# A change to a kernel

A Trainium2 kernel in raw Bass. Each change is traced through the code before it is run; then its result is given, and at the end why.

## The inputs

The reference program's inputs, by name, type and shape:

~~~text
L0_attn_x: float32 [8, 512, 256]
L0_attn_wq: float32 [256, 256]
L0_attn_wk: float32 [256, 256]
L0_attn_wv: float32 [256, 256]
L0_attn_wo: float32 [256, 256]
L0_ffn_router_w: float32 [64, 256]
L0_ffn_w_gate: float32 [64, 256, 192]
L0_ffn_w_up: float32 [64, 256, 192]
L0_ffn_w_down: float32 [64, 192, 256]
L0_ffn_ws_gate_up: float32 [256, 384]
L0_ffn_ws_down: float32 [192, 256]
L1_attn_Wq: float32 [512, 256]
L1_attn_Wkv_down: float32 [64, 256]
L1_attn_Wk_up: float32 [512, 64]
L1_attn_Wv_up: float32 [512, 64]
L1_attn_Wo: float32 [256, 512]
L1_ffn_Wq: float32 [256, 512]
L1_ffn_Wk: float32 [256, 512]
L1_ffn_Ws: float32 [256, 40]
L1_ffn_Wd: float32 [256, 40]
L1_ffn_Wv: float32 [5, 256, 64]
L1_ffn_Wo: float32 [5, 64, 256]
~~~

## The kernel

This version passes the check below. Parts that the changes do not touch are left out, as marked.

~~~python
from contextlib import ExitStack
import numpy as np
import concourse.bass as bass
from concourse import mybir
F32 = mybir.dt.float32
F32R = mybir.dt.float32r
BF16 = mybir.dt.bfloat16
I32 = mybir.dt.int32
U32 = mybir.dt.uint32
ALU = mybir.AluOpType
ACT = mybir.ActivationFunctionType
AX = mybir.AxisListType.X
P = 128
B, N, D = 8, 512, 256
T = B * N
NT = N // P
DC = D // P
EPS = 1e-5
H0, DH0 = 16, 16
GH = 4
NG = H0 // GH
QV = DH0 + 2
SL = 64
RING = 2 * GH
CLAMP = 1e-6
SURE = 1e-3
E, K, F, CAP = 64, 8, 192, 128
FC = F - P
ROW = D + E
SLOTS = E * CAP
LOW = -3.0e38
H1, DH1, R1 = 8, 64, 64
C1 = H1 * DH1 // P
SE, SEL = 5, 2
SV = SE * DH1
class Tally:
    def __init__(self, sem):
        self.sem, self.n, self.turn, self.per, self.first = sem, 0, None, 0, 0
    def add(self, n=1, back=0):
        self.n += n
        v = self.n - back
        return v if self.turn is None else self.turn * self.per + v
    def enter(self, turn, per):
        self.turn, self.per, self.first = turn, per, self.n
    def leave(self, turns):
        assert self.n - self.first == self.per, (str(self.sem), self.n - self.first, self.per)
        self.turn, self.n = None, self.first + turns * self.per
class View:
    def __init__(self, sems, per, turns):
        self.sems, self.per, self.turns = sems, per, turns
        self.t, self.turn, self.value = {}, None, None
    def tally(self, name):
        if name not in self.t:
            self.t[name] = Tally(self.sems[name.split("/")[0]])
            if self.turn is not None:
                self.t[name].enter(self.turn, self.per[name.split("/")[0]])
        return self.t[name]
    def next(self, name, n=1):
        return self.tally(name).add(n)
    def due(self, name, lag, n=1):
        self.value = self.tally(name).add(n, back=lag)
        return not (isinstance(self.value, int) and self.value <= 0)
    def all_due(self, name):
        return self.due(name, 0, 0)
    def enter(self, turn):
        self.turn = turn
        for name, t in self.t.items():
            t.enter(turn, self.per[name.split("/")[0]])
    def leave(self):
        self.turn = None
        for t in self.t.values():
# ... lines 72 to 84 stand in the diff
TO_DVE = [
    (0, "late", "stats", 0, "after"), (0, "late", "take_group", 2, "before"), (0, "late", "place_group", 2, "before"),
    (0, "late", "norm", 0, "after"),
    (1, "early", "shared", 0, "before2"), (1, "early", "shared", 1, "before2"),
    (2, "early", "values", 0, "after"), (2, "early", "values", 1, "after"), (2, "late", "take_group", 3, "before"),
    (2, "late", "norms", 0, "after"), (2, "late", "place_group", 3, "before"), (2, "late", "clamp_sign", 0, "after"),
    (3, "early", "clamp_apply", 0, "after"), (3, "late", "output", 0, "before"), (3, "late", "output", 1, "before"),
    (3, "late", "stats2", 0, "before"),
    (4, "late", "take_group", 0, "this"), (4, "late", "split", 0, "after"), (4, "late", "split", 1, "after"),
    (4, "late", "place_group", 0, "this"), (4, "late", "norm2", 0, "before"),
    (5, "late", "split", 2, "after"), (5, "late", "logits", 0, "before"), (5, "late", "gate_up", 0, "before"),
    (5, "late", "gate_up", 1, "before"), (5, "late", "split", 3, "after"),
    (6, "early", "gate_up", 2, "before"), (6, "early", "gate_up", 3, "before"), (6, "late", "take_group", 1, "this"),
    (6, "late", "split", 4, "after"), (6, "late", "split", 5, "after"), (6, "late", "place_group", 1, "this"),
    (7, "early", "slots", 0, "before"), (7, "late", "split", 6, "after"), (7, "late", "split", 7, "after"),
    (7, "late", "weights", 0, "before"),
]
D_PRODUCTS = ("shared", "place_group", "values", "output", "clamp_sign", "clamp_apply", "logits", "gate_up", "slots")
D_COUNT = sum(t[2] in D_PRODUCTS for t in TO_DVE) + H0
A_COUNT = len(TO_ACT)
REFILLS = 2 * PAIRS
SCATTERS = NT * K // PAIRS
PER_BATCH = dict(
    x_in=16, res_in=16, var=1, rstd=1, xn=1, signs=1, clamps=1, work_d=D_COUNT, took_d=D_COUNT, work_a=A_COUNT - REFILLS,
    refill_in=REFILLS, took_a=A_COUNT, split=PAIRS, scores=2 * H0, scores_free=2 * H0, root=H0, w=H0,
    p=H0, pv=H0, o_sb=NG, ao=1, x1=1, var2=1, rstd2=1, xn2=1, mask=1, shifted=1, exps=1,
    weights=1, slots=1, scattered=16 * NT * K, gu=1, silu=1, hid=1, acc=1,
    xn2_out=16, weights_out=16, acc_out=16,
)
def stage_one(nc, sems, sb, ps, dram, cst, TIDF):
    x_b, xn_b, pw_b, acc_b, table = dram
    ident, strict, ones16, onesf, selq, mhalf = (cst[k] for k in ("ident", "strict", "ones16", "onesf", "selq", "mhalf"))
    wqkv, wo, wrt, wgu, wdn = (cst[k] for k in ("wqkv", "wo", "wrt", "wgu", "wdn"))
    eoff, dum, koff = cst["eoff"], cst["dum"], cst["koff"]
    XL = sb("XL", [P, NT, D])
    XT = sb("XT", [P, DC, N])
    QK = sb("QK", [P, 2, PAIRS, NT, 2, QV])
    SQ = sb("SQ", [P, 2, N])
    ST = sb("ST", [P, 2, 2, 2 * NT, SL])
    QT = sb("QT", [P, PAIRS, N], F32R)
    KT = sb("KT", [P, PAIRS, N], F32R)
    V = [sb(f"VAL{i}", [P, NT, H0, DH0 + 1]) for i in range(2)]
    TT = sb("TT", [P, RING, NT, N])
    SS = sb("SS", [P, GH, NT, N])
    OS = sb("OS", [P, N])
    AO = sb("AO", [P, NT, D])
    X1 = sb("X1", [P, NT, D])
    GU = sb("GU", [P, NT, 2 * F])
    LG = sb("LG", [P, NT, E])
    MM = sb("MM", [P, NT, E])
    MK = sb("MK", [P, NT, E])
    MKB = sb("MKB", [P, NT, E], BF16)
    LS = sb("LS", [P, NT, E])
    PW = sb("PW", [P, NT, E])
    V2 = sb("V2", [P, NT, E])
    CNT = sb("CNT", [P, E])
    M8 = sb("M8", [P, NT, K])
    K8 = sb("K8", [P, NT, K])
    KO = sb("KO", [P, NT * K])
    IDX = sb("IDX", [P, NT * K], U32)
    TID = sb("TID", [P, NT], U32)
    NR = sb("NR", [P, 2, PAIRS, NT, 2])
    AM = [sb(f"AM{i}", [P, 2, PAIRS, NT, 2]) for i in range(2)]
    RR = sb("RR", [P, 2, PAIRS, NT, 2])
    MX = sb("MX", [P, 2])
    MS = sb("MS", [2, 2])
    SLOW = sb("SLOW", [P, 2])
    SLOWI = [sb(f"SLOWI{i}", [P, 1], I32) for i in range(2)]
    RI = sb("RI", [P, NT, GH])
    stat = [sb(f"stat{i}", [P, NT, 6]) for i in range(2)]
    mv = [sb(f"mv{i}", [P, NT, 2]) for i in range(2)]
    var = [sb(f"var{i}", [P, NT]) for i in range(2)]
    rstd = [sb(f"rstd{i}", [P, NT]) for i in range(2)]
    sm = sb("sm", [P, NT, 2])
    SC = [ps(f"SC{i}", [P, 2, N]) for i in range(2)]
    OB = ps("OB", [P, N])
    WKD = [ps(f"WKD{i}", [P, N]) for i in range(2)]
    WKA = ps("WKA", [P, N])
    def flags(b):
        return dict(this=0 <= b < B, before=1 <= b <= B, after=-1 <= b < B - 1, before2=2 <= b <= B + 1)
    def pipeline(cycle, first=None, last=None):
        v = View(sems, {}, 1)
        v.items = 0
        if first:
            first(v)
        for b in range(-1, B + 2):
            for p in range(PAIRS):
                cycle(v, b, b % 2, p, **flags(b))
        if last:
            last(v)
    def a_slot(v, parts, par, p, slot, **of):
        for at, s, name, i, whose in TO_ACT:
            if at == p and s == slot and of[whose]:
                parts[name](v, i, par)
    def d_tasks(v, parts, par, p, when, **of):
        for at, w, name, i, whose in TO_DVE:
            if at == p and w in when and name in parts and of[whose]:
                parts[name](v, i, par)
# ... lines 183 to 186 left out
    with block as block:
        @block.sync
        def _(sp):
            def first(v):
                sp.dma_start(XL[:], x_b[0]).then_inc(sems["x_in"], 16)
            def cycle(v, b, par, p, this, before, after, before2):
                if p == 1 and before2:
# ... lines 194 to 202 left out
                    sp.dma_start(xn_b[b - 1], XL[:]).then_inc(sems["xn2_out"], 16)
                    v.tally("xn2_out").add(16)
                if p == 6:
                    if before:
                        if v.all_due("xn2_out"):
                            sp.wait_ge(sems["xn2_out"], v.value)
                        sp.wait_ge(sems["mask"], v.next("mask"))
                    elif after:
                        sp.wait_ge(sems["signs"], b + 2)
                    if after and (not isinstance(b, int) or b + 2 < B):
                        sp.dma_start(XL[:], x_b[b + 2]).then_inc(sems["x_in"], 16)
                if p == 7 and before:
                    sp.wait_ge(sems["weights"], v.next("weights"))
                    sp.dma_start(pw_b[b - 1], PW[:]).then_inc(sems["weights_out"], 16)
            def last(v):
                for name in ("acc_out", "xn2_out", "weights_out"):
                    sp.wait_ge(sems[name], 16 * B)
            pipeline(cycle, first, last)
        @block.tensor
        def _(pe):
            def item_d(v):
                if v.due("took_d", 2):
                    pe.wait_ge(sems["took_d"], v.value)
                return bank_d(v)
            def item_a(v):
                if v.due("took_a", 1):
                    pe.wait_ge(sems["took_a"], v.value)
                return WKA
            def turned_in(v):
                if v.all_due("took_a"):
                    pe.wait_ge(sems["took_a"], v.value)
            def transposes(v, src, c0, n=P):
                bank = item_a(v)
                for j in range(NT):
                    ins = pe.transpose(bank[0:n, j * P:(j + 1) * P], src[:, j, c0:c0 + n], ident[:])
                ins.then_inc(sems["work_a"], 1)
            def product(bank, j, w, n, c0=0):
                for c in range(DC):
                    ins = pe.matmul(bank[:, c0:c0 + n], XT[:, c, j * P:(j + 1) * P], w[:, c, :],
                                    start=(c == 0), stop=(c == DC - 1))
                return ins
            def turn(v, c, par):
                if c == 0:
                    pe.wait_ge(sems["xn"], v.next("xn"))
                transposes(v, XL, c * P)
            def project(v, j, par):
                turned_in(v)
                product(item_a(v), j, wqkv[:, :, 0:2 * D], 2 * D).then_inc(sems["work_a"], 1)
            def values(v, i, par):
                turned_in(v)
                bank = item_d(v)
                product(bank, 2 * i, wqkv[:, :, 2 * D:3 * D], D)
                product(bank, 2 * i + 1, wqkv[:, :, 2 * D:3 * D], D, D).then_inc(sems["work_d"], 1)
            def clamp_sign(v, i, par):
                pe.wait_ge(sems["signs"], v.next("signs"))
                pe.transpose(item_d(v)[0:2, 0:P], MX[:], ident[:]).then_inc(sems["work_d"], 1)
            def clamp_apply(v, i, par):
                pe.wait_ge(sems["clamps"], v.next("clamps"))
                pe.matmul(item_d(v)[:, 0:2], onesf[0:2, :], MS[:], start=True, stop=True).then_inc(sems["work_d"], 1)
            def refill(v, i, par):
                pair, side = i // 2, i % 2
                if side == 0:
                    pe.wait_ge(sems["split"], v.next("split"))
                bank = item_a(v)
                for j in range(NT):
                    ins = pe.transpose(bank[:, j * P:(j + 1) * P],
                                       ST[:, pair % 2, side, 2 * j:2 * j + 2, :].rearrange("p a b -> p (a b)"), ident[:])
                ins.then_inc(sems["refill_in"], 1)
            def scores(v, pair, r):
                h2, half = r // 2, r % 2
                lo, hi = SL * h2, SL * h2 + 3 * QV
                if v.due("scores_free", 2):
                    pe.wait_ge(sems["scores_free"], v.value)
                for m in range(2):
                    mt = 2 * half + m
                    ins = pe.matmul(SC[half][:, m, :], KT[lo:hi, pair, mt * P:(mt + 1) * P], QT[lo:hi, pair, :],
                                    start=True, stop=True)
                ins.then_inc(sems["scores"], 1)
            def query_norms(v, pair):
                for h2 in range(2):
# ... lines 283 to 298 stand in the diff
                bank = item_d(v)
                for j in range(NT):
                    ins = pe.transpose(bank[:, j * P:(j + 1) * P], OS[:, j * P:(j + 1) * P], ident[:])
                ins.then_inc(sems["work_d"], 1)
            def turn_ao(v, c, par):
                if c == 0:
                    pe.wait_ge(sems["ao"], v.next("ao"))
                transposes(v, AO, c * P)
            def output(v, i, par):
                turned_in(v)
                bank = item_d(v)
                product(bank, 2 * i, wo, D)
                product(bank, 2 * i + 1, wo, D, D).then_inc(sems["work_d"], 1)
            def turn2(v, c, par):
                if c == 0:
                    pe.wait_ge(sems["xn2"], v.next("xn2"))
                transposes(v, XL, c * P)
            def logits(v, i, par):
                turned_in(v)
                bank = item_d(v)
                for j in range(NT):
                    ins = product(bank, j, wrt, E, j * E)
                ins.then_inc(sems["work_d"], 1)
            def gate_up(v, j, par):
                product(item_d(v), j, wgu, 2 * F).then_inc(sems["work_d"], 1)
            def slots(v, i, par):
                pe.wait_ge(sems["mask"], v.next("mask"))
                bank = item_d(v)
                for j in range(NT + 1):
                    for i in range(min(j + 1, NT)):
                        ins = pe.matmul(bank[:, j * E:(j + 1) * E], strict[:] if i == j else ones16[:],
                                        MKB[:, i, :], start=(i == 0), stop=(i == min(j, NT - 1)))
                ins.then_inc(sems["work_d"], 1)
            def turn_hid(v, c, par):
                if c == 0:
                    pe.wait_ge(sems["hid"], v.next("hid"))
                transposes(v, GU, c * (F - P))
            def shared(v, i, par):
                turned_in(v)
                bank = item_d(v)
                for j in (2 * i, 2 * i + 1):
                    out = bank[:, D * (j % 2):D * (j % 2) + D]
                    pe.matmul(out, XT[:, 0, j * P:(j + 1) * P], wdn[:, 0, :], start=True, stop=False)
                    ins = pe.matmul(out, XT[P - FC:P, 1, j * P:(j + 1) * P], wdn[P - FC:P, 1, :], start=False, stop=True)
                ins.then_inc(sems["work_d"], 1)
            a_parts = dict(turn=turn, project=project, refill=refill, turn_ao=turn_ao, turn2=turn2, turn_hid=turn_hid)
            d_parts = dict(values=values, clamp_sign=clamp_sign, clamp_apply=clamp_apply, place_group=place_group,
                           output=output, logits=logits, gate_up=gate_up, slots=slots, shared=shared)
# ... lines 347 to 364 stand in the diff
                if follows:
                    scores(v, ahead, 1)
                a_slot(v, a_parts, par, p, 4, **of)
                d_tasks(v, d_parts, par, p, ("late",), **of)
                a_slot(v, a_parts, par, p, 5, **of)
                a_slot(v, a_parts, par, p, 6, **of)
                if follows:
                    query_norms(v, ahead)
            pipeline(cycle)
        @block.vector
        def _(dve):
            slow = [None, None]
            def stats_of(v, x, i, name):
                for j in range(NT):
                    dve.bn_stats(stat[i][:, j, :], x[:, j, :])
                dve.drain()
                for j in range(NT):
                    dve.bn_aggr(mv[i][:, j, :], stat[i][:, j, :])
                dve.drain()
                dve.tensor_scalar(var[i][:], mv[i][:, :, 1], EPS, None, ALU.add).then_inc(sems[name], 1)
            def normalise(v, out, x, i, name, ready):
                dve.wait_ge(sems[name], v.next(name))
                for j in range(NT):
                    ins = dve.tensor_scalar(out[:, j, :], x[:, j, :], mv[i][:, j, 0:1], rstd[i][:, j:j + 1],
                                            ALU.subtract, ALU.mult)
                ins.then_inc(sems[ready], 1)
            def stats(v, i, par):
                dve.wait_ge(sems["x_in"], v.next("x_in", 16))
                stats_of(v, XL, 0, "var")
            def norm(v, i, par):
                normalise(v, XL, XL, 0, "rstd", "xn")
            def values(v, i, par):
                dve.wait_ge(sems["work_d"], v.next("work_d"))
                bank = bank_d(v)
                dve.tensor_copy(V[1 - par][:, 2 * i:2 * i + 2, :, 0:DH0].rearrange("p j h d -> p (j h) d"),
                                bank[:].rearrange("p (g d) -> p g d", d=DH0)).then_inc(sems["took_d"], 1)
            def norms(v, i, par):
                for side in range(2):
                    qk = QK[:, side].rearrange("p q j h d -> p (q j h) d")[:, :, 0:DH0]
                    sq = SQ[:].rearrange("p a (g d) -> p (a g) d", d=DH0)
                    dve.tensor_tensor(sq, qk, qk, ALU.mult)
                    dve.drain()
                    dve.tensor_reduce(NR[:, side].rearrange("p q j h -> p (q j h)"), sq, AX, ALU.add)
                    dve.drain()
                am = AM[1 - par]
                dve.tensor_scalar(am[:], NR[:], -1.0, 1.0, ALU.mult, ALU.add)
                dve.drain()
                flat = am[:].rearrange("p s q j h -> p (s q j h)")
                dve.tensor_reduce(MX[:, 0:1], flat, AX, ALU.max)
                dve.tensor_reduce(MX[:, 1:2], flat, AX, ALU.min)
                dve.drain()
                dve.tensor_scalar(MX[:, 1:2], MX[:, 1:2], -1.0, None, ALU.mult).then_inc(sems["signs"], 1)
            def clamp_sign(v, i, par):
                dve.wait_ge(sems["work_d"], v.next("work_d"))
                bank = bank_d(v)
                dve.tensor_reduce(MS[:, 0:1], bank[0:2, 0:P], AX, ALU.max).then_inc(sems["took_d"], 1)
                dve.drain()
                dve.tensor_scalar(MS[:, 1:2], MS[:, 0:1], -SURE, None, ALU.is_gt)
                dve.drain()
                dve.tensor_copy(MS[:, 0:1], MS[:, 1:2]).then_inc(sems["clamps"], 1)
            def clamp_apply(v, i, par):
                am = AM[1 - par][:].rearrange("p s q j h -> p s (q j h)")
                nr, rr = (t[:].rearrange("p s q j h -> p s (q j h)") for t in (NR, RR))
                qk = QK[:].rearrange("p s q j h d -> p s (q j h) d")
                dve.wait_ge(sems["work_d"], v.next("work_d"))
                bank = bank_d(v)
                dve.tensor_scalar(SLOW[:], bank[:, 0:2], 1.5, None, ALU.is_gt).then_inc(sems["took_d"], 1)
                dve.drain()
                dve.tensor_scalar(SLOW[:, 1:2], SLOW[:, 0:1], -1.0, 1.0, ALU.mult, ALU.add)
                dve.tensor_copy(SLOWI[1 - par][:], SLOW[:, 0:1])
                dve.drain()
                dve.tensor_scalar(rr, am, SLOW[:, 1:2], SLOW[:, 0:1], ALU.mult, ALU.add)
                dve.drain()
                dve.reciprocal(rr, rr)
                dve.drain()
                dve.tensor_scalar(rr[:, 1], rr[:, 1], -4.0, None, ALU.mult)
                dve.drain()
                dve.tensor_tensor(qk[:, 0, :, DH0], nr[:, 0], rr[:, 0], ALU.mult)
                dve.tensor_copy(qk[:, 0, :, DH0 + 1], rr[:, 0])
                dve.tensor_scalar(qk[:, 1, :, DH0], rr[:, 1], -0.5, None, ALU.mult)
                dve.scalar_tensor_tensor(qk[:, 1, :, DH0 + 1], nr[:, 1], -0.5, rr[:, 1], ALU.mult, ALU.mult)
                flat = QK[:].rearrange("p s q j h d -> p (s q j h) d")[:, :, 0:DH0]
                dve.tensor_tensor(flat, flat, RR[:].rearrange("p s q j h -> p (s q j h)").unsqueeze(2)
                                  .to_broadcast([P, NT * 2 * H0, DH0]), ALU.mult)
                dve.drain()
            def split(v, pair, par):
                if v.due("refill_in", 4, 2):
                    dve.wait_ge(sems["refill_in"], v.value)
                q, k = (QK[:, side, pair].rearrange("p j h d -> p (j h) d") for side in range(2))
                q_st, k_st = (ST[:, pair % 2, side] for side in range(2))
# ... lines 455 to 461 left out
            def room(v, h2):
                if h2 == 0 and v.due("pv", RING, 2):
                    dve.wait_ge(sems["pv"], v.value)
                if h2 == 0 and v.due("w", GH, 2):
                    dve.wait_ge(sems["w"], v.value)
            def distances_slow(v, par, pair):
                dve.wait_ge(sems["work_d"], v.next("work_d", 2))
                for h2 in range(2):
                    dve.tensor_scalar(SQ[:, h2, :], bank_d(v)[:], -1.0, 1.0, ALU.mult, ALU.add).then_inc(sems["took_d"], 1)
                dve.drain()
                for h2 in range(2):
                    h = 2 * pair + h2
                    tt, ss = TT[:, h % RING], SS[:, h % GH]
                    room(v, h2)
                    for half in range(2):
                        dve.wait_ge(sems["scores"], v.next("scores"))
                        for m in range(2):
                            mt = 2 * half + m
                            dve.tensor_scalar(ss[:, mt, :], SQ[:, h2, :], AM[par][:, 1, pair, mt, h2:h2 + 1], CLAMP,
                                              ALU.mult, ALU.max)
                            dve.drain()
                            dve.reciprocal(ss[:, mt, :], ss[:, mt, :])
                            dve.drain()
                            dve.scalar_tensor_tensor(tt[:, mt, :], SC[half][:, m, :], 0.0, ss[:, mt, :], ALU.max, ALU.mult)
                            dve.drain()
                            ins = dve.scalar_tensor_tensor(ss[:, mt, :], tt[:, mt, :], 2.0, tt[:, mt, :], ALU.add, ALU.mult)
                            dve.drain()
                        ins.then_inc(sems["scores_free"], 1)
            def distances(v, par, pair):
                for h2 in range(2):
                    h = 2 * pair + h2
                    tt, ss = TT[:, h % RING], SS[:, h % GH]
# ... lines 494 to 502 left out
                        dve.wait_ge(sems["work_d"], v.next("work_d", 2))
                        dve.sem_inc(sems["took_d"], 2)
            def scores(v, par, pair):
                if pair == 0:
                    slow[par] = dve.value_load(SLOWI[par][0:1, 0:1])
                kept, items = {k: t.n for k, t in v.t.items()}, v.items
                with dve.If(slow[par] > 0):
                    distances_slow(v, par, pair)
# ... lines 511 to 513 left out
                with dve.Else():
                    distances(v, par, pair)
                v.items = items + 2
                dve.drain()
            def take_group(v, g, par):
                dve.wait_ge(sems["pv"], v.next("pv/groups", GH))
                dve.tensor_copy(OS[:], OB[:]).then_inc(sems["o_sb"], 1)
            def place_group(v, g, par):
                dve.wait_ge(sems["work_d"], v.next("work_d"))
                bank = bank_d(v)
                view = bank[:].rearrange("p (j r d) -> p j r d", j=NT, r=GH)
                dve.reciprocal(RI[:], view[:, :, :, DH0])
                dve.drain()
                out = AO[:].rearrange("p j (h d) -> p j h d", d=DH0)[:, :, GH * g:GH * g + GH, :]
                for j in range(NT):
                    ins = dve.tensor_tensor(out[:, j], view[:, j, :, 0:DH0],
                                            RI[:, j, :].unsqueeze(2).to_broadcast([P, GH, DH0]), ALU.mult)
                ins.then_inc(sems["took_d"], 1)
# ... lines 532 to 537 left out
                dve.wait_ge(sems["work_d"], v.next("work_d"))
                x1 = X1[:, 2 * i:2 * i + 2, :].rearrange("p j d -> p (j d)")
                dve.tensor_tensor(x1, x1, bank_d(v)[:], ALU.add).then_inc(sems["took_d"], 1)
# ... lines 541 to 543 left out
            def norm2(v, i, par):
                if v.due("xn2_out", 16, 16):
# ... lines 546 to 548 left out
                dve.wait_ge(sems["work_d"], v.next("work_d"))
                bank = bank_d(v)
                dve.tensor_copy(LG[:], bank[:, 0:NT * E].rearrange("p (j e) -> p j e", e=E)).then_inc(sems["took_d"], 1)
# ... lines 552 to 563 left out
                dve.wait_ge(sems["work_d"], v.next("work_d"))
                dve.tensor_copy(GU[:, j, :], bank_d(v)[:, 0:2 * F]).then_inc(sems["took_d"], 1)
# ... lines 566 to 568 left out
            def slots(v, i, par):
                dve.wait_ge(sems["work_d"], v.next("work_d"))
# ... lines 571 to 576 left out
                   .then_inc(sems["took_d"], 1)
# ... lines 578 to 597 left out
                if v.due("scattered", 16 * NT * K, 16 * NT * K):
# ... lines 599 to 604 left out
            def weights(v, i, par):
                dve.wait_ge(sems["exps"], v.next("exps"))
                if v.due("weights_out", 16, 16):
# ... lines 608 to 619 left out
                dve.wait_ge(sems["work_d"], v.next("work_d"))
                x1 = X1[:, 2 * i:2 * i + 2, :].rearrange("p j d -> p (j d)")
                dve.tensor_tensor(x1, x1, bank_d(v)[:], ALU.add).then_inc(sems["took_d"], 1)
# ... lines 623 to 625 left out
            parts = dict(stats=stats, norm=norm, values=values, norms=norms, clamp_sign=clamp_sign, clamp_apply=clamp_apply,
                         split=split, take_group=take_group, place_group=place_group, output=output, stats2=stats2,
                         norm2=norm2, logits=logits, gate_up=gate_up, slots=slots, weights=weights, shared=shared)
            def first(v):
                dve.memset(CNT[:], 0.0)
                dve.memset(ST[:], 0.0)
                dve.memset(OB[:], 0.0)
                for i in range(2):
                    dve.memset(V[i][:], 1.0)
                dve.drain()
            def cycle(v, b, par, p, **of):
                if of["this"]:
                    scores(v, par, p)
                d_tasks(v, parts, par, p, ("early", "late"), **of)
            pipeline(cycle, first)
        @block.scalar
        def _(act):
            def root(v, h):
                act.wait_ge(sems["scores_free"], v.next("scores_free", 2))
                act.activation(SS[:, h % GH], SS[:, h % GH], ACT.Sqrt).then_inc(sems["root"], 1)
            def logarithm(v, h):
                act.wait_ge(sems["w"], v.next("w"))
                act.activation(TT[:, h % RING], TT[:, h % RING], ACT.Ln, bias=1.0)
            def numerator(v, h):
                act.drain()
                act.activation(TT[:, h % RING], TT[:, h % RING], ACT.Exp, scale=-1.0).then_inc(sems["p"], 1)
# ... lines 652 to 654 left out
            def project(v, j, par):
                act.wait_ge(sems["work_a"], v.next("work_a"))
                act.activation(QK[:, :, :, j, :, 0:DH0].rearrange("p s q h d -> p (s q) h d"),
                               WKA[:].rearrange("p (g h d) -> p g h d", h=2, d=DH0), ACT.Copy).then_inc(sems["took_a"], 1)
            def refill(v, i, par):
                act.wait_ge(sems["refill_in"], v.next("refill_in"))
                act.activation((QT, KT)[i % 2][:, i // 2, :], WKA[:], ACT.Copy).then_inc(sems["took_a"], 1)
            parts = dict(turn=to_xt, turn_ao=to_xt, turn2=to_xt, turn_hid=to_xt, project=project, refill=refill)
            def cycle(v, b, par, p, **of):
                roots = of["this"] if p else of["before"]
                numerators = of["this"] if p > 1 else of["before"]
                h_root, h_num = 2 * ((p - 1) % PAIRS), 2 * ((p - 2) % PAIRS)
                a_slot(v, parts, par, p, 0, **of)
                if roots:
                    root(v, h_root)
                a_slot(v, parts, par, p, 1, **of)
                if roots:
                    root(v, h_root + 1)
                a_slot(v, parts, par, p, 2, **of)
                if p == 7 and of["before"]:
# ... lines 675 to 679 left out
                a_slot(v, parts, par, p, 3, **of)
                if numerators:
                    numerator(v, h_num)
                a_slot(v, parts, par, p, 4, **of)
                if numerators:
                    logarithm(v, h_num + 1)
                a_slot(v, parts, par, p, 5, **of)
                if numerators:
                    numerator(v, h_num + 1)
                if p == 6 and of["before"]:
                    act.wait_ge(sems["shifted"], v.next("shifted"))
                    act.activation(LS[:], LS[:], ACT.Exp).then_inc(sems["exps"], 1)
                a_slot(v, parts, par, p, 6, **of)
            pipeline(cycle)
        @block.gpsimd
        def _(pool):
# ... lines 696 to 698 left out
            def add_root(v, h):
                pool.wait_ge(sems["root"], v.next("root"))
                tt = TT[:, h % RING].rearrange("p a b -> p (a b)")
                ss = SS[:, h % GH].rearrange("p a b -> p (a b)")
# ... lines 703 to 707 left out
            def cycle(v, b, par, p, this, before, after, before2):
                if this if p else before:
                    for h2 in range(2):
                        add_root(v, 2 * ((p - 1) % PAIRS) + h2)
# ... lines 712 to 715 left out
                if p < PAIRS - 1 and before2:
                    scatter(v, SCATTERS * (p + 1))
                if p == PAIRS - 1 and before:
# ... lines 719 to 728 left out
def stage_two(nc, sems, sb, ps, dram, ident):
# ... lines 730 to 751 left out
    def experts(eng, first, step, last):
# ... lines 753 to 756 left out
        with eng.Fori(0, TURNS) as turn:
            v.enter(turn)
            for u in range(UN):
                step(v, UN * turn + UN + u, u, True, True)
# ... lines 761 to 764 left out
    with nc.Block() as block:
        @block.sync
        def _(sp):
            def step(v, e, u, before, after):
                if v.due("y", UN):
# ... lines 770 to 776 left out
        def _(pool):
# ... lines 778 to 782 left out
            def add(v, u):
                if v.due("added", 16, 16):
# ... lines 785 to 803 left out
        def _(pe):
# ... lines 805 to 820 left out
            def down(v, u):
                pe.wait_ge(sems["he"], v.next("he"))
                if v.due("ys", 2):
# ... lines 824 to 840 left out
        def _(act):
            def step(v, e, u, before, after):
                act.wait_ge(sems["gu_e"], v.next("gu_e"))
                if v.due("h_e", 2):
# ... lines 845 to 847 left out
                if v.due("y", 2):
# ... lines 849 to 853 left out
        def _(dve):
# ... lines 855 to 860 left out
            def weigh(v, e, u):
                dve.wait_ge(sems["y"], v.next("y"))
                if v.due("added", 32, 16):
# ... lines 864 to 875 left out
            def step(v, e, u, before, after):
# ... lines 877 to 882 left out
                if v.due("h_tr", 2):
# ... lines 884 to 911 left out
def stage_three(nc, sems, sb, ps, dram, w, ident):
# ... lines 913 to 949 left out
    S = [ps(f"S{i}", [P, N]) for i in range(2)]
# ... lines 951 to 961 left out
    def passes(eng, parts, unit=None, begin=None, end=None, ends_turn=None):
# ... lines 963 to 985 left out
        with eng.Fori(0, TURNS) as turn:
            v.enter(turn)
            run(1, 2, 2, (turn + 1, OUT_1), (turn + 1, PREP_2), (turn, OUT_2),
                (turn + 1, STREAM))
            run(2, 1, 1, (turn + 3, PREP_1))
# ... lines 991 to 1000 left out
    with nc.Block() as block:
# ... lines 1002 to 1043 left out
        def _(pe):
            def item(v, reader):
                name = "free_" + reader.lower()
                if v.due(name, 1):
# ... lines 1048 to 1137 left out
            def turn(v, u):
# ... lines 1139 to 1142 left out
            def attend(v, kind, u):
                h, j = u // NT, u % NT
                if j == 0:
                    if v.due("head", 2):
                        pe.wait_ge(sems["head"], v.value)
                    if kind == 2:
                        pe.wait_ge(sems["vh"], v.next("vh"))
                pe.wait_ge(sems["in_" + "da"[u % 2]], v.next("in_" + "da"[u % 2]))
                for m in range(NT):
                    ins = pe.matmul(OP[h % 2][:, j, 0:DH1], PT[u % 2][:, m, :], VN[kind][:, m, h * DH1:(h + 1) * DH1],
                                    start=(m == 0), stop=(m == NT - 1))
                ins.then_inc(sems["pv_" + "da"[u % 2]], 1)
# ... lines 1155 to 1157 left out
            def unit(v, kind, u, before, after):
                turn(v, u)
# ... lines 1160 to 1163 left out
                if u > 0:
                    attend(v, kind, u - 1)
                elif before:
                    attend(v, before, UNITS - 1)
            def end(v, kind):
                attend(v, kind, UNITS - 1)
# ... lines 1170 to 1181 left out
        def _(act):
# ... lines 1183 to 1193 left out
            def numerators(v, u):
                h, j = u // NT, u % NT
                if j == 0:
                    if v.due("head", 2):
                        act.wait_ge(sems["head"], v.value)
                act.wait_ge(sems["peak"], v.next("peak"))
                if u % 2 == 0:
                    if v.due("turned_d", 1):
# ... lines 1202 to 1206 left out
            def unit(v, kind, u, before, after):
# ... lines 1208 to 1211 left out
                if u % 2:
                    act.wait_ge(sems["turned_a"], v.next("turned_a"))
                    if v.due("pv_a", 1):
# ... lines 1215 to 1224 left out
        def _(dve):
# ... lines 1226 to 1236 left out
            def stats(v, second, b):
# ... lines 1238 to 1240 left out
                if v.due("normed", 1):
# ... lines 1242 to 1277 left out
            def choose(v, i, b):
# ... lines 1279 to 1294 left out
                if i == 3:
                    count = CN[:].rearrange("p (j s h) e -> p j s h e", j=NT, s=2)
                    if v.due("vh", H1, H1):
# ... lines 1298 to 1309 left out
            def close(v, kind, h):
# ... lines 1311 to 1313 left out
                if kind == 2:
                    if v.due("gadd", 2):
# ... lines 1316 to 1321 left out
            def unit(v, kind, u, before, after):
# ... lines 1323 to 1326 left out
                if u % 2 == 0:
                    dve.wait_ge(sems["turned_d"], v.next("turned_d"))
                    if v.due("pv_d", 1):
# ... lines 1330 to 1408 left out
        sems = {n: top.enter_context(nc.semaphore(n)) for n in names}
# ... lines 1410 to 1445 left out
def setup(nc, sems, sb, cst, tidf, weights, dram):
# ... lines 1447 to 1450 left out
    with ExitStack() as own:
# ... lines 1452 to 1455 left out
        with nc.Block() as block:
# ... lines 1457 to 1475 left out
            def _(pool):
# ... lines 1477 to 1488 left out
                for r in (DH0, DH0 + 2 * QV, SL + DH0, SL + DH0 + 2 * QV):
# ... lines 1490 to 1508 left out
def kernel(**inputs):
# ... lines 1510 to 1532 left out
    build(nc, *args.values(), l1w, out)
    r = _run(nc, [arrays], core_ids=[0])
    return r.results[0]["out"]
~~~

## The check

Each version is built for the chip and then run in the instruction-level simulator with its race detector on. The run must end, and the outputs must be finite and agree with the reference within bounds. A version can fail by a data race, a semaphore race, a deadlock, NaN or inf, wrong values, a read of memory that it has not written, or a refusal by the build. The simulator fills memory that was never written with NaN and refuses most reads of bytes that still belong to an earlier tile. The race detector takes semaphore waits and drains, with what follows from them, as order. Queue order serves between TensorE's matmuls and transposes, except in the row-tile case below; on another engine it does not order a compute instruction's write after an earlier compute instruction's read, whatever the distance. It also counts as data races, when nothing orders them, two engines on one PSUM bank and 32-partition quadrant, reads included; two matmuls from different row tiles of one tiling mode into one bank and quadrant; and two Pool instructions in which different Q7 cores both read or both write the same 16 partitions, the cores being counted from each operand's start partition. A wait on an engine's compute instruction covers its earlier compute instructions. Most reads of SBUF or PSUM bytes last written under another tensor's name are refused, padding included.

## Change 1, to the kernel above

~~~diff
--- before.py
+++ after.py
@@ -72,13 +72,13 @@
             t.leave(self.turns)
 PAIRS = H0 // 2
 TO_ACT = [
-    (0, 3, "turn_hid", 0, "before2"), (0, 4, "turn_hid", 1, "before2"),
-    (0, 5, "refill", 12, "this"), (0, 6, "refill", 13, "this"), (1, 0, "refill", 14, "this"), (1, 1, "refill", 15, "this"),
-    (1, 3, "turn", 0, "after"), (1, 4, "turn", 1, "after"),
-    (1, 5, "project", 0, "after"), (1, 6, "project", 1, "after"), (2, 0, "project", 2, "after"), (2, 1, "project", 3, "after"),
-    (3, 3, "turn_ao", 0, "before"), (3, 4, "turn_ao", 1, "before"),
-    (5, 0, "refill", 0, "after"), (5, 1, "refill", 1, "after"), (5, 2, "refill", 2, "after"),
-    (5, 3, "turn2", 0, "before"), (5, 4, "turn2", 1, "before"), (5, 5, "refill", 3, "after"),
+    (0, 1, "turn_hid", 0, "before2"), (0, 2, "turn_hid", 1, "before2"),
+    (0, 4, "refill", 12, "this"), (0, 5, "refill", 13, "this"), (0, 6, "refill", 14, "this"), (1, 0, "refill", 15, "this"),
+    (1, 1, "turn", 0, "after"), (1, 2, "turn", 1, "after"),
+    (1, 4, "project", 0, "after"), (1, 5, "project", 1, "after"), (1, 6, "project", 2, "after"), (2, 0, "project", 3, "after"),
+    (3, 1, "turn_ao", 0, "before"), (3, 2, "turn_ao", 1, "before"),
+    (5, 0, "refill", 0, "after"), (5, 1, "turn2", 0, "before"), (5, 2, "turn2", 1, "before"),
+    (5, 3, "refill", 1, "after"), (5, 4, "refill", 2, "after"), (5, 5, "refill", 3, "after"),
     (6, 0, "refill", 4, "after"), (6, 1, "refill", 5, "after"), (6, 3, "refill", 6, "after"), (6, 4, "refill", 7, "after"),
     (7, 0, "refill", 8, "after"), (7, 1, "refill", 9, "after"), (7, 3, "refill", 10, "after"), (7, 4, "refill", 11, "after"),
 ]
@@ -283,16 +283,20 @@
                     lo, hi = SL * h2, SL * h2 + 3 * QV
                     pe.matmul(item_d(v)[:], selq[lo:hi, :], QT[lo:hi, pair, :], start=True, stop=True)\
                         .then_inc(sems["work_d"], 1)
-            def attend(v, par, pair):
-                if pair % 2 == 0 and v.due("o_sb", 1):
-                    pe.wait_ge(sems["o_sb"], v.value)
-                pe.wait_ge(sems["p"], v.next("p", 2))
-                for mt in range(NT):
-                    for h in (2 * pair, 2 * pair + 1):
-                        r = 32 * (h % GH)
-                        ins = pe.matmul(OB[r:r + DH0 + 1, :], V[par][:, mt, h, :], TT[:, h % RING, mt, :],
-                                        start=(mt == 0), stop=(mt == NT - 1))
-                ins.then_inc(sems["pv"], 2)
+            def attend(v, par, p, mt, this, before, **of):
+                if not (this if p >= 3 else before):
+                    return
+                pair, values_of = ((p - 3) % PAIRS, V[par if p >= 3 else 1 - par])
+                if mt == 0:
+                    if pair % 2 == 0 and v.due("o_sb", 1):
+                        pe.wait_ge(sems["o_sb"], v.value)
+                    pe.wait_ge(sems["p"], v.next("p", 2))
+                for h in (2 * pair, 2 * pair + 1):
+                    r = 32 * (h % GH)
+                    ins = pe.matmul(OB[r:r + DH0 + 1, :], values_of[:, mt, h, :], TT[:, h % RING, mt, :],
+                                    start=(mt == 0), stop=(mt == NT - 1))
+                if mt == NT - 1:
+                    ins.then_inc(sems["pv"], 2)
             def place_group(v, g, par):
                 if v.all_due("o_sb"):
                     pe.wait_ge(sems["o_sb"], v.value)
@@ -347,18 +351,18 @@
             def cycle(v, b, par, p, **of):
                 follows = of["this"] if p < PAIRS - 1 else of["after"]
                 ahead = (p + 1) % PAIRS
+                attend(v, par, p, 0, **of)
                 a_slot(v, a_parts, par, p, 0, **of)
                 if of["this"]:
                     scores(v, p, 2)
-                a_slot(v, a_parts, par, p, 1, **of)
+                attend(v, par, p, 1, **of)
                 if of["this"]:
                     scores(v, p, 3)
-                if p >= 3 and of["this"]:
-                    attend(v, par, p - 3)
-                if p < 3 and of["before"]:
-                    attend(v, 1 - par, p + PAIRS - 3)
+                d_tasks(v, d_parts, par, p, ("early",), **of)
+                a_slot(v, a_parts, par, p, 1, **of)
+                attend(v, par, p, 2, **of)
                 a_slot(v, a_parts, par, p, 2, **of)
-                d_tasks(v, d_parts, par, p, ("early",), **of)
+                attend(v, par, p, 3, **of)
                 if follows:
                     scores(v, ahead, 0)
                 a_slot(v, a_parts, par, p, 3, **of)
~~~

### Trace

1. Hunks in order.
 - `TO_ACT`: same number of entries, new slots. It touches bank WKA, `took_a`, `work_a`, `refill_in`, and through ACT the buffers XT, QK, QT and KT.
 - `attend`: split into four calls by `mt`. It touches bank OB, V, TT, and semaphores `o_sb`, `p`, `pv`.
 - `cycle` on the tensor queue: the `attend` quarters are spread out, and the early `d_tasks` move up, ahead of `a_slot` 1 and of quarters 2 and 3. This touches WKD, `work_d`, `took_d`.

2. Does the WKA order still agree between PE and ACT? Both queues walk slots 0 to 6 with `a_slot` over the same list. For p=5 both give refill 0, turn2 0, turn2 1, refill 1, refill 2, refill 3. For p=0 both give turn_hid 0, turn_hid 1, refill 12, 13, 14, and for p=1 refill 15 at slot 0. Refills stay in ascending order. `item_a` adds one to `took_a` per item on PE, and ACT increments once per item. The totals (`A_COUNT`, `REFILLS`) do not change.

3. Do the refills still find their splits, and the splits their refills? DVE `split` of pair q waits `refill_in >= 2(q+1) - 4` within a batch. Split 2 (p=5, late) needs refills 0 and 1, at slots 0 and 3, both ahead of PE's late tasks. Split 3 needs refill 3, at slot 5. Before that PE issues logits, gate_up 0 and gate_up 1; gate_up 1 needs only logits taken, and DVE takes logits right after split 2. Split 7 (p=7) needs refill 11, at slot 4 of p=7. Refill 14 at (0,6) needs split 7, on DVE in p=7. No cycle arises here.

4. Does XT keep its contents until its readers are done? `turn` now sits at (1,1) and (1,2). `shared` at (1, early) reads XT from turn_hid, and early tasks now precede `a_slot` 1. So `shared` is queued first, and ACT's write of XT waits on `work_a` from a later transpose, which covers the earlier matmuls. `turn_hid` at (0,1) follows `gate_up` at (6, early). `turn_ao` at (3,1) follows `values` at (2, early). `turn2` at (5,1) follows `output` at (3, late). `turned_in` waits for every item so far, so projects at (1,4) onward see both halves. This hunk alone holds.

5. Can `attend` at the head of a cycle deadlock? At p=5 it takes pair 2 and waits `p` for it. ACT emits the numerators of pair p-2 in its cycle, so pair 2 comes in ACT cycle 4. That cycle depends on PE items of cycle 4 and earlier, on roots of pair 3 (whose scores came in PE cycle 3), and on pool roots of pair 2. None of these lies behind PE cycle 5. DVE's `room` for pair G waits `pv >= 2(G+1) - 8`, that is the attend of pair G-4, made in PE cycle G-1. For p=0 the pair is (0-3)%8 = 5, with numerators in ACT cycle 7. The lines of ACT at p=7 are left out (675 to 679), but what they take comes from earlier cycles as far as the printed lines show.

6. Is the accumulation in OB broken by spreading it? The heads of a pair go to rows 32*(h%4), so to different quadrants. For pair 2 these are heads 4 and 5, rows 0 and 32. `start` at mt=0 clears only the bits of the bank on the quadrants written, as the Trainium skill says in its PSUM page, and in between only other banks (SC, WKA, WKD) are written. The matmuls stay in program order. `pv` rises by 2 on the last quarter, as before. `o_sb` is still added once per even pair at mt=0, so `place_group`'s `all_due` reads the same numbers.

7. Indices: old `p + PAIRS - 3` for p<3 equals (p-3)%8, and V is `V[1 - par]` there, `V[par]` for p>=3. The gate `this if p >= 3 else before` matches. At b=-1 nothing runs; at b=B only p=0, 1, 2 run.

8. What do the moved early tasks pass on their way? They now stand after quarters 0 and 1 and before quarters 2 and 3. The early entries are p=1 `shared`, p=2 `values`, p=3 `clamp_apply`, p=6 `gate_up`, p=7 `slots`. Which of their DVE counterparts write something `attend` reads, that is V or TT? `values` does:
 `dve.tensor_copy(V[1 - par][:, 2 * i:2 * i + 2, :, 0:DH0]...`.
 At p=2 `before` holds for attend, with pair (2-3)%8 = 7, and `values_of = V[1 - par]`. It is the same buffer.

9. Run b=1, par=1, p=2. `this`, `before` and `after` all hold. PE issues:
 - attend mt=0 reads V[0][:, 0, 14:16]; project 3 (slot 0); scores 2 of pair 2;
 - attend mt=1 reads V[0][:, 1, 14:16]; scores 3;
 - values 0 into a WKD bank, `work_d`+1; values 1 into the other, `work_d`+1;
 - `a_slot` 1 at p=2 is empty;
 - attend mt=2 reads V[0][:, 2, 14:16]; `a_slot` 2 is empty; attend mt=3 reads V[0][:, 3, 14:16], then `pv`+2.
 
 DVE, after pair 2's distances, runs values 0 (`work_d`), writing V[0][:, 0:2], then values 1 (`work_d`), writing V[0][:, 2:4] over all 16 heads.

10. Does anything order DVE's write of V[0][:, 2:4] after PE's reads at mt=2 and 3? DVE's wait is `work_d`, raised by the last matmul of values 1, which stands ahead of mt=2 in the PE queue. It covers earlier instructions only. `pv` is raised after mt=3, but DVE next waits on it for that pair in `take_group` 3 at (2, late), after the write. `room` for pair 2 asks only for the attend of pair 6 (pair G-4), made in PE cycle 1. So nothing does.
 Values 0 is safe: it writes j=0 and 1, whose readers mt=0 and mt=1 are ahead of its product. In the old order all of `attend` preceded the early tasks, so values 1's `work_d` covered mt=2 and 3.

11. Could PE be held so that the reverse order is fixed? Between values 1 and mt=3 PE has no wait, so nothing makes DVE's write come first either. The access pair is a matmul read against a Vector write with no semaphore path. It recurs for each b from 1 to 6, on every schedule. Values may also come out wrong, for the batch b+1 values of V could enter pair 7 of batch b-1, but the detector meets the race first.

12. The other moved tasks: `shared`, `clamp_apply`, `gate_up` and `slots` write X1, SLOW, SLOWI, RR, QK, GU and slot data on DVE, none read by `attend`. The item order on WKD (query norms, early, late) matches DVE's.

13. Weighing: the slot moves and the split accumulation hold. The move of early tasks ahead of quarters 2 and 3 leaves DVE's `values` 1 write of V[1 - par][:, 2:4] unordered with PE's reads for pair 7 at p=2. Forecast: a data race in SBUF on the VAL buffers, first at b=1, p=2.

Verdict before the run: it fails with a data race (chance of passing: 4 in 100).

### Result

The version failed with a data race.

~~~text
RaceCondition: Single-core race (core 0)
WRITE(VAL0) without proper synchronization with prior op READ(VAL0) which is PE instruction #387, but this WRITE is only synchronized with PE instructions through #386.
Prior Instruction I-785 :  PE Matmult out=[dt.float32@OB_set+32768:[[512, 17], [1, 512]]] in=[dt.float32@TT_set+13312:[[16384, 128], [1, 512]], dt.float32@VAL0_set+782:[[1088, 128], [1, 17]]] start_tensor_calc=False stop_tensor_calc=False tile_size=(128, 32) tile_position=(0, 64) 
Current Instruction I-5210 : DVE TensorCopy wait:S[work_d]>=35 out=[dt.float32@VAL0_set+544:[[1088, 128], [17, 32], [1, 16]]] in=[dt.float32@WKD1_set:[[512, 128], [1, 512]]]  update:S[took_d]++1
~~~

## Trying a fix

Steps 9 and 10 found it. #387 reads VAL0+782 = 2*272 + 14*17, so mt 2, head 14; `work_d`>=35 reaches only #386, the end of `values` 1. The product must follow quarter 3; making both `values` late does so without moving `shared` behind `turn`.

~~~diff
--- before.py
+++ after.py
@@ -87,5 +87,5 @@
     (0, "late", "norm", 0, "after"),
     (1, "early", "shared", 0, "before2"), (1, "early", "shared", 1, "before2"),
-    (2, "early", "values", 0, "after"), (2, "early", "values", 1, "after"), (2, "late", "take_group", 3, "before"),
+    (2, "late", "values", 0, "after"), (2, "late", "values", 1, "after"), (2, "late", "take_group", 3, "before"),
     (2, "late", "norms", 0, "after"), (2, "late", "place_group", 3, "before"), (2, "late", "clamp_sign", 0, "after"),
     (3, "early", "clamp_apply", 0, "after"), (3, "late", "output", 0, "before"), (3, "late", "output", 1, "before"),
~~~

Both products now stand behind all four quarters at p=2, so their `work_d` covers every read of the old V. List order keeps WKD items matched, and counts do not change. `scores` of pair 3 now precede them, but need only `scores_free` from distances of pair 2, which DVE runs before its tasks. XT stays intact until `turn_ao` at p=3. The remaining risk is a fault in the moved slots that rests on left-out lines. Chance of passing: 88 in 100.

The patched version passed the check.

The pass confirms that the last `values` write is now ordered after all four quarters; the patched version was not run on a chip. The patch cures the fault. It gives up both products' place ahead of quarters 2 and 3 and of `scores` 0 and 1 of pair 3. By the code, moving `values` 1 alone would do, since `values` 0 writes only what quarters 0 and 1 read; that was not run. "The product must follow quarter 3" is too strict: by the code a DVE wait for pair 7's `pv` before the copy of `values` 1 would order it too (not run).

## Why change 1 failed

The deciding rule is in the check: a wait on an engine's compute instruction covers its earlier compute instructions, and a PE increment says nothing of matmuls queued behind it.

The copy and the `work_d` wait stand in the passing kernel too. There `attend` was issued whole before the early tasks, so `work_d` covered it.

On a chip the Trainium skill's architecture page calls unsynchronised concurrent access a real hazard; pair 7 could get another batch's values (not run).

The trace in hindsight. Steps 8 to 10 decided it, and they hold: the same VAL buffer at p=2, with quarters 2 and 3 queued behind `values` 1's increment.

Step 5 is false in "roots of pair 3 (whose scores came in PE cycle 3)": `scores` 0 and 1 of pair 3 are issued in PE cycle 2, as `ahead`, and only 2 and 3 in cycle 3. Its conclusion stands. Step 4's "This hunk alone holds" is also false by the code: the new `TO_ACT` needs the early tasks moved up, because in the old `cycle` slots 1 and 2 at p=1 precede them, so `turn` would overwrite XT before `shared` read it. Its findings hold for the two hunks together; no run tested either alone.

Step 5 also leans on ACT's left-out p=7 lines, and step 12 on left-out lines of `slots`. The pass of the patched version, which keeps the new slots and the split `attend`, settles the deadlock and bank doubts for the simulator. Step 11's wrong values were not run.

To carry over. When a block of reads is split and other work is queued between its parts, check each semaphore that formerly covered the whole block: an increment now ahead of the last reads does not by itself protect the bytes they read from the engine that waits on it.
